# A change to a kernel

A Trainium2 kernel in raw Bass. Each change is traced through the code before it is run; then its result is given, and at the end why.

## The inputs

From the reference program:

~~~python
kernel_name = 'mk_flamingo_gated_d4_seqx_r8_309f21'
~~~

The reference program's inputs, by name, type and shape:

~~~text
x: float32 [2, 512, 128]
ctx_1024: float32 [2, 77, 128]
mask_Bx1xSxS2_if1: int32 [2, 1, 512, 77]
g_xattn: float32 [4]
g_ffn: float32 [4]
L0_xattn_w_sim: float32 [384]
L0_xattn_b_sim: float32 [1]
L0_xattn_W_qv: float32 [512, 128]
L0_xattn_b_qv: float32 [128]
L0_ffn_w1_shared: float32 [128, 512]
L0_ffn_w2_shared: float32 [512, 128]
L0_ffn_w1_routed: float32 [8, 128, 512]
L0_ffn_w2_routed: float32 [8, 512, 128]
L0_ffn_w_router: float32 [128, 8]
L1_xattn_Wq: float32 [128, 1024]
L1_xattn_Wk: float32 [128, 1024]
L1_xattn_Wv: float32 [128, 1024]
L1_xattn_Wo: float32 [1024, 128]
L1_ffn_w1: float32 [512, 128]
L1_ffn_b1: float32 [512]
L1_ffn_w2: float32 [128, 512]
L1_ffn_b2: float32 [128]
L2_xattn_Wq: float32 [128, 128]
L2_xattn_Wk: float32 [128, 128]
L2_xattn_Wv: float32 [128, 128]
L2_xattn_Wo: float32 [128, 128]
L2_xattn_bo: float32 [128]
L2_ffn_w_gate: float32 [512, 128]
L2_ffn_w_up: float32 [512, 128]
L2_ffn_w_down: float32 [128, 512]
L3_xattn_Wq: float32 [128, 128]
L3_xattn_bq: float32 [128]
L3_xattn_Wk: float32 [128, 128]
L3_xattn_bk: float32 [128]
L3_xattn_Wv: float32 [128, 128]
L3_xattn_bv: float32 [128]
L3_ffn_Wr: float32 [128, 8]
L3_ffn_br: float32 [8]
L3_ffn_W1: float32 [8, 128, 512]
L3_ffn_b1: float32 [8, 512]
L3_ffn_W2: float32 [8, 512, 128]
L3_ffn_b2: float32 [8, 128]
~~~

## The kernel

This version passes the check below. Parts that the changes do not touch are left out, as marked.

~~~python
from contextlib import ExitStack
import numpy as np
import concourse.bass as bass
from concourse import mybir
ALU = mybir.AluOpType
ACT = mybir.ActivationFunctionType
F32 = mybir.dt.float32
BF16 = mybir.dt.bfloat16
F32R = mybir.dt.float32r
I32 = mybir.dt.int32
U32 = mybir.dt.uint32
AX = mybir.AxisListType.X
RMAX = bass.bass_isa.ReduceOp.max
RADD = bass.bass_isa.ReduceOp.add
P = 128
B, SEQ, D = 2, 512, 128
TB = SEQ // P
T = B * TB
R = 77
E = 8
FF = 512
C = FF // P
H = 16
HR = H * R
CH = -(-HR // P)
HB = 512 // R
HEADS = [(h, min(h + HB, H)) for h in range(0, H, HB)]
DH1, DH2 = 64, D // H
# ... lines 29 to 42 stand in the diff
    def __init__(self, banks, full, free, keys):
        self.banks, self.full_sems, self.free_sems = banks, full, free
        self.use = {k: (i % len(banks), i // len(banks)) for i, k in enumerate(keys)}
        assert len(self.use) == len(keys)
    def bank(self, key):
        return self.banks[self.use[key][0]]
    def full(self, key):
        return self.full_sems[self.use[key][0]]
    def free(self, key):
        return self.free_sems[self.use[key][0]]
# ... lines 53 to 56 left out
    def filled(self, key):
        return self.full(key), self.use[key][1] + 1
    def freed(self, key):
        return self.free(key), self.use[key][1] + 1
def bank_keys():
    s = ["cb0"]
    o = []
# ... lines 64 to 78 stand in the diff
    s += [("sh", 0, c) for c in range(C)]
    t += [("v2", b, i) for b in range(B) for i in range(len(TCH))]
# ... lines 81 to 88 left out
    for layer in ("L1x", "L2x"):
# ... lines 90 to 108 left out
    t += [("lnT", "L3x", b) for b in range(B)]
    s += [("s3", b) for b in range(B)]
# ... lines 111 to 117 stand in the diff
    return s, t, o
def program(nc, a, out):
    ctx = ExitStack()
    with ctx:
        def sb(name, shape, dt=F32):
            return ctx.enter_context(nc.sbuf_tensor(name, shape, dt))
        def sem(name):
            return ctx.enter_context(nc.semaphore(name))
        x = sb("x", [P, T, D])
        ctx_rows = sb("ctx_rows", [R, B, D])
        ctxT = sb("ctxT", [P, B, R])
        gates = sb("gates", [P, 8])
        simw = sb("simw", [P, 3])
        b_sim = sb("b_sim", [1, 1])
        wqv0 = sb("wqv0", [P, 4, D])
# ... lines 133 to 137 left out
        wqT1 = sb("wqT1", [P, H * DH1 // P, D])
        wkv1 = sb("wkv1", [P, 2, H * DH1])
        wo1 = sb("wo1", [P, H * DH1 // P, D])
# ... lines 141 to 149 left out
        wr3 = sb("wr3", [P, E])
        br3 = sb("br3", [1, E])
        b1_3 = sb("b1_3", [P, E, C])
        ident = sb("ident", [P, P])
        identb = sb("identb", [P, P], BF16)
        ones = sb("ones", [P, P])
        iota8 = sb("iota8", [P, E])
        iotaj = sb("iotaj", [P, NB])
# ... lines 158 to 166 stand in the diff
        n1 = sb("n1", [P, B, CH, D])
# ... lines 168 to 171 left out
        m3 = sb("m3", [P, B * R])
        cb3 = sb("cb3_row", [1, B * R])
# ... lines 174 to 181 left out
        wsc = sb("wsc", [P, 20])
# ... lines 183 to 189 stand in the diff
        att_all = sb("att_all", [P, B * TB * (R + P)])
        att = att_all[:, 0:B * TB * R].rearrange("p (b t r) -> p b t r", b=B, t=TB)
        attT = att_all[0:R, B * TB * R:].rearrange("r (b n) -> r b n", b=B)
# ... lines 193 to 195 left out
        hqT, prodT = hq_prod[:, 0, :, :], hq_prod[:, 1, :, :]
        bat = sb("bat", [P, B, 12])
        wb0 = sb("wb0", [P, B, D])
# ... lines 199 to 210 left out
        pos = sb("pos", [P, K2, T], U32)
        eidf = sb("eidf", [P, NB])
        eid = sb("eid", [P, NB], U32)
        hT = sb("hT", [P, 2, C, TB * P])
        acc = sb("acc", [P, B, TB, D])
# ... lines 216 to 219 left out
        hmax = sb("hmax", [P, B * C + 2])
# ... lines 221 to 227 stand in the diff
        b1s = sb("b1s", [P, B, C])
        pr = sb("pr", [P, 3, HR])
# ... lines 230 to 235 left out
        guT = hqb[:, :, :].rearrange("p c n -> p (c n)").rearrange("p (t c k) -> p t c k", t=T, c=C)
# ... lines 237 to 242 stand in the diff
        w2s = acc[:, :, :, :].rearrange("p b t d -> p b (t d)")
# ... lines 244 to 257 stand in the diff
               hq_prod[:, :, :, :].rearrange("p w b n -> p (w b n)")[:, 0:HR]]
        b2_flat = m1[:, :, :].rearrange("p b n -> p (b n)")[0:1, 0:E * D]
# ... lines 260 to 265 left out
                        [sem(f"{name}{i}_free") for i in range(len(part))], keys)
# ... lines 267 to 275 stand in the diff
            return ld_sem[name], 16 * DMAS[name]
        const_ready = sem("const_ready")
        pool_step = sem("pool_step")
# ... lines 279 to 282 left out
        zero_ready = sem("zero_ready")
        xg_zero = sem("xg_zero")
# ... lines 285 to 300 stand in the diff
        bmax_ready = sem("bmax_ready")
# ... lines 302 to 308 stand in the diff
        p_exp = sem("p_exp")
# ... lines 310 to 322 left out
        x_final = sem("x_final")
# ... lines 324 to 329 stand in the diff
            if n % TB == TB - 1:
                return O.filled((layer, n // TB))
# ... lines 332 to 335 left out
        def _(sp):
            def ld(name, dst, src):
# ... lines 338 to 351 stand in the diff
            ld("l1x", wqT1[:, :, :], a["wqT1"])
            ld("l1x", wo1[:, :, :], a["wo1"])
# ... lines 354 to 357 left out
            ld("l3x", row_bv3[:, :], a["bv3"])
            ld("shared", experts[:, E, 0, :], a["w1_s"])
# ... lines 360 to 366 stand in the diff
            ld("l1f", b2_1[:, :], a["b2_1"].partition_broadcast(P))
            ld("l2f", fw_gu[:, :, :], a["fw_gu"])
# ... lines 369 to 372 left out
            def weights(j):
                if j >= NW:
                    sp.wait_ge(*O.filled(("dn", j - NW)))
                e = sp.value_load(eid[0:1, j:j + 1], min_val=0, max_val=E - 1)
                sp.dma_start(experts[:, j % NW, :, :].rearrange("p w n -> p (w n)"),
# ... lines 378 to 394 stand in the diff
            sp.wait_ge(*O.filled(("L1x", B - 1)))
            ld("l3f", b2_flat, a["b2_3"])
            outr = out.rearrange("b (t p) d -> p (b t) d", p=P)
            for b in range(B):
                sp.wait_ge(x_final, b + 1)
                sp.dma_start(outr[:, b * TB:b * TB + TB, :], x[:, b * TB:b * TB + TB, :]).then_inc(stored, 16)
            sp.wait_ge(stored, 16 * B)
        @block.gpsimd
# ... lines 403 to 422 stand in the diff
            pool.tensor_copy(identb[:, :], ident[:, :]).then_inc(const_ready, 1)
# ... lines 424 to 432 stand in the diff
            def add_bias(layer, bias, gate):
                first = (B + 1) * (layer == "L2x")
# ... lines 435 to 438 left out
                for b in range(B):
                    rows = x[:, b * TB:b * TB + TB, :]
# ... lines 441 to 443 left out
            def weight_totals():
                pool.wait_ge(wstat_ready, 1)
                pool.partition_all_reduce(wall[:, 0:2], wstat[:, 0:2], P, RMAX)
                pool.partition_all_reduce(wall[:, 2:5], wstat[:, 2:5], P, RADD).then_inc(wall_ready, 1)
            def normalise(layer):
                for n in range(T):
                    pool.wait_ge(p_recip, T * (layer == "L2x") + n + 1)
                    v = pr4[n % 4].rearrange("p (h r) -> p h r", h=H)
                    pool.tensor_tensor(v, v, psums[:, n % 4, 1, :].unsqueeze(2).to_broadcast([P, H, R]),
# ... lines 453 to 480 stand in the diff
                act.wait_ge(*ring_.filled(key))
                act.activation(dst, src, ACT.Copy).then_inc(ring_.free(key), 1)
            def copy_chunks(key, dst, c0, c1):
                bank = TR.bank(key)
                act.wait_ge(*TR.filled(key))
# ... lines 486 to 491 left out
                ins.then_inc(TR.free(key), 1)
            def transposed(layer, b):
                copy_out(TR, ("lnT", layer, b), lnTf[:, b * SEQ:b * SEQ + SEQ], TR.bank(("lnT", layer, b))[:, :])
# ... lines 495 to 500 stand in the diff
                for i in range(3):
# ... lines 502 to 507 left out
            for b in range(B):
                act.wait_ge(*S.freed(("sim", b)))
                act.activation(att[:, b, :, :], att[:, b, :, :], ACT.Exp).then_inc(att_exp, 1)
# ... lines 511 to 531 stand in the diff
            act.activation(k3T[:, :], S.bank("k3")[:, 0:B * R], ACT.Identity, bias=b3x[:, 1:2]).then_inc(S.free("k3"), 1)
# ... lines 533 to 566 left out
            def attention(layer, scale):
                base = T * (layer == "L2x")
# ... lines 569 to 623 left out
            for b in range(B):
                act.wait_ge(*S.freed(("s3", b)))
                act.activation(att[:, b, :, :], att[:, b, :, :], ACT.Exp, scale=D ** -0.5).then_inc(att_exp, 1)
# ... lines 627 to 633 stand in the diff
                    key = ("h3", b, c)
                    act.wait_ge(*S.filled(key))
                    act.activation(hT[:, b, c, :], S.bank(key)[:, :], ACT.Relu,
                                   bias=b1s[:, b, c:c + 1]).then_inc(S.free(key), 1)
        @block.tensor
        def _(pe):
            def acquire(ring_, key):
# ... lines 641 to 652 stand in the diff
                bank = acquire(TR, key)[:, :].bitcast(BF16)
                pe.wait_ge(xq_ready, B * (layer == "L2f") + b + 1)
                for t in range(TB):
                    ins = pe.transpose(bank[:, t * P:t * P + P], xqb[:, b * TB + t, :], identb[:, :])
                ins.then_inc(TR.full(key), 1)
# ... lines 658 to 679 left out
            pe.wait_ge(*S.freed("cb0"))
# ... lines 681 to 693 stand in the diff
                    for h in range(h0, h1):
                        p0, c = DH1 * (h // NK1), h % NK1
# ... lines 696 to 701 stand in the diff
                pe.matmul(bank[:, 0:1], ones[:, :], bat[:, b, 2:3], start=True, stop=True)
                for t in range(TB):
# ... lines 704 to 730 stand in the diff
                pe.wait_ge(*S.freed("k3"))
                pe.matmul(bank[:, 0:B * R], w3x[:, 0, :], k3T[:, :], start=True, stop=True)
                pe.matmul(bank[0:1, B * R:2 * B * R], b3x[:, 0:1], k3T[:, :], start=True, stop=True).then_inc(S.full("m3"), 1)
                bank = acquire(S, "v3")
                for b in range(B):
# ... lines 736 to 744 stand in the diff
                    ins = pe.matmul(bank[:, t * E:t * E + E], lnT[:, b * TB + t, :], w_router[:, :], start=True, stop=True)
# ... lines 746 to 751 stand in the diff
            pe.matmul(bank[:, 0:T * E], before[:, :], takenf, start=True, stop=False)
            for i in range(1, T):
                pe.matmul(bank[:, i * E:T * E], onesb[:, :], takenf[:, 0:(T - i) * E], start=False, stop=i == T - 1)
# ... lines 755 to 762 stand in the diff
            pe.matmul(bank[:, B * R:2 * B * R], w2x[:, 2, :], ctxTf, start=True, stop=True).then_inc(S.full("kv2"), 1)
            pe.wait_ge(*loaded("l3x"))
# ... lines 765 to 785 left out
            def group(g):
# ... lines 787 to 793 stand in the diff
                pe.wait_ge(*TR.freed(("xgT", j // 4)))
                pe.wait_ge(w_loaded[j % NW], 16 * (j // NW + 1))
# ... lines 796 to 943 left out
            for b in range(B):
                transpose_rows("L3x", b)
# ... lines 946 to 955 stand in the diff
                pe.wait_ge(att_ready, B + b + 1)
                for t in range(TB):
                    ins = pe.transpose(bank[0:R, t * P:t * P + P], att[:, b, t, :], ident[:, :])
                ins.then_inc(TR.full(("aT3", b)), 1)
            for b in range(B):
# ... lines 961 to 965 left out
                ins.then_inc(O.full(("L3x", b)), 1)
            for b in range(B):
# ... lines 968 to 982 stand in the diff
                    bank = acquire(S, ("h3", b, c))
                    pe.wait_ge(*lnT_done("L3f", b))
                    pe.matmul(bank[:, :], w1s[:, b, c * P:c * P + P], lnTf[:, b * SEQ:b * SEQ + SEQ],
                              start=True, stop=True).then_inc(S.full(("h3", b, c)), 1)
# ... lines 987 to 998 stand in the diff
            steps = [0]
            def step(ins):
# ... lines 1001 to 1023 stand in the diff
                rows = x[:, b * TB:b * TB + TB, :]
                dve.wait_ge(*O.filled(key))
                dve.scalar_tensor_tensor(rows, O.bank(key)[:, :].rearrange("p (t d) -> p t d", t=TB),
                                         G[:, gate:gate + 1], rows, ALU.mult, ALU.add).then_inc(O.free(key), 1)
# ... lines 1028 to 1035 left out
            dve.tensor_scalar(cb0[:, :], S.bank("cb0")[0:1, 0:B * R], b_sim[:, 0:1], None, ALU.add).then_inc(S.free("cb0"), 1)
# ... lines 1037 to 1067 left out
            for b in range(B):
# ... lines 1069 to 1074 stand in the diff
                                  ALU.mult).then_inc(S.free(("hc", b)), 1)
# ... lines 1076 to 1090 stand in the diff
                dve.wait_ge(*S.filled(key))
                dve.tensor_copy(logits[:, b * TB:b * TB + TB, :],
                                S.bank(key)[:, 0:TB * E].rearrange("p (t e) -> p t e", t=TB)).then_inc(S.free(key), 1)
                dve.wait_ge(*S.freed(key))
# ... lines 1095 to 1156 left out
            def add_shared(b):
                key = ("shy", b)
                rows = x[:, b * TB:b * TB + TB, :]
                dve.wait_ge(*O.filled(key))
                dve.scalar_tensor_tensor(rows, O.bank(key)[:, :].rearrange("p (t d) -> p t d", t=TB), G[:, 4:5], rows,
# ... lines 1162 to 1169 stand in the diff
                                                   ALU.mult, ALU.add)
# ... lines 1171 to 1186 left out
            def attention(layer, finish):
                base = T * (layer == "L2x")
# ... lines 1189 to 1221 left out
            for b in range(B):
                rows = ln[:, b * TB:b * TB + TB, :]
# ... lines 1224 to 1243 left out
            for b in range(B):
                key = ("L1f", b)
                q, rows = qtmp[:, b, :, :], x[:, b * TB:b * TB + TB, :]
# ... lines 1247 to 1306 left out
                softmax_out(b, B + b + 1)
# ... lines 1308 to 1321 stand in the diff
                e = dve.value_load(top3i[0:1, b, 0:1], min_val=0, max_val=E - 1)
                dve.tensor_copy(w1s[:, b, :], ex_flat[:, bass.ds(e * (2 * FF), FF)])
# ... lines 1324 to 1326 left out
            for b in range(B):
                rows, key = x[:, b * TB:b * TB + TB, :], ("L3f", b)
# ... lines 1329 to 1331 left out
def layout(i):
    def rows(w, n):
# ... lines 1334 to 1372 left out
~~~

## The check

Each version is built for the chip and then run in the instruction-level simulator with its race detector on. The run must end, and the outputs must be finite and agree with the reference within bounds. A version can fail by a data race, a semaphore race, a deadlock, NaN or inf, wrong values, a read of memory that it has not written, or a refusal by the build. The simulator fills memory that was never written with NaN and refuses most reads of bytes that still belong to an earlier tile.

## Change 1, to the kernel above

~~~diff
--- before.py
+++ after.py
@@ -29,14 +29,14 @@
 NK1 = H * DH1 // P
 K2 = 2
 NB = (SEQ * B * K2 + E * (P - 1)) // P
-NW = E
+NW = 5
+W = D + 4
 GRP = [(g, min(g + 4, NB)) for g in range(0, NB, 4)]
 HALVES = [(h, min(h + 3, half + H // 2)) for half in (0, H // 2) for h in range(half, half + H // 2, 3)]
 TCH = [(c, min(c + 4, CH)) for c in range(0, CH, 4)]
 EPS = 1e-5
 MAGIC = 1.5 * 2.0 ** 23
 MASKED = -(2.0 ** 100)
-GUESS = 1593268703.0
 QP = 127.0
 LAYERS = ["L0x", "L0f", "L1x", "L1f", "L2x", "L2f", "L3x", "L3f"]
 class Ring:
@@ -64,15 +64,18 @@
     t = [("lnT", "L0x", b) for b in range(B)]
     s += [("kv1", 0, i) for i in range(3)]
     s += [("sim", b) for b in range(B)]
-    s += [("hc", b) for b in range(B)]
+    s += ["cw1"]
     t += [("aT0", b) for b in range(B)]
     s += [("hq", b) for b in range(B)]
+    s += [("hc", b) for b in range(B)]
     o += [("L0x", b) for b in range(B)]
+    s += [("kv1", 1, i) for i in range(3)]
     t += [("lnT", "L0f", b) for b in range(B)]
-    s += [("router", b) for b in range(B)]
-    s += [("kv1", 1, i) for i in range(3)]
+    s += [("router", 0)]
+    s += [("m1", i) for i in range(len(HALVES) // 2)]
+    s += [("router", 1)]
     s += ["rank"]
-    s += [("m1", i) for i in range(len(HALVES))]
+    s += [("m1", i) for i in range(len(HALVES) // 2, len(HALVES))]
     s += [("n1T", i) for i in range(len(HALVES))]
     s += ["kv2", "k3", "m3", "v3"]
     t += [("n1", b, i) for b in range(B) for i in range(len(TCH))]
@@ -111,7 +114,6 @@
     t += [("aT3", b) for b in range(B)]
     o += [("L3x", b) for b in range(B)]
     t += [("lnT", "L3f", b) for b in range(B)]
-    s += [("mean", b) for b in range(B)]
     s += [("pick", b) for b in range(B)]
     s += [("h3", b, c) for b in range(B) for c in range(C)]
     o += [("L3f", b) for b in range(B)]
@@ -158,9 +160,9 @@
         before = sb("before", [P, P], BF16)
         onesb = sb("onesb", [P, P], BF16)
         headmask = sb("headmask", [P, H])
-        inv_seq = sb("inv_seq", [P, 1])
         magic = sb("magic", [P, 1])
         G = sb("G", [P, 8])
+        minus_half = sb("minus_half", [P, TB])
         m0 = sb("m0", [P, B, R])
         cb0 = sb("cb0_row", [1, B * R])
         m1 = sb("m1", [P, B, HR])
@@ -183,7 +185,7 @@
         bn = sb("bn", [P, T, 6])
         mv = sb("mv", [P, T, 2])
         rstd = sb("rstd", [P, T])
-        newton = sb("newton", [P, B, 3, TB])
+        var = sb("var", [P, B, TB])
         ln = sb("ln", [P, T, D])
         lnT = sb("lnT", [P, T, P])
         lnTf = lnT[:, :, :].rearrange("p t n -> p (t n)")
@@ -221,7 +223,7 @@
         hall = sb("hall", [P, 2])
         tsc = sb("tsc", [P, 8, T])
         gub = sb("gub", [P, 2, FF], BF16)
-        mean3 = sb("mean3", [P, B])
+        sum3 = sb("sum3", [P, B])
         sc3 = sb("sc3", [1, B, 8])
         top3 = sb("top3", [1, B, 8])
         top3i = sb("top3i", [1, B, 8], U32)
@@ -237,6 +239,7 @@
         qtmp = wqT1[:, :, :].rearrange("p (b t) d -> p b t d", b=B)
         b2s = wb0[0:1, :, :]
         mask = att_all[:, 0:B * TB * R].rearrange("p (n r) -> p n r", r=R).bitcast(I32)
+        cw1 = hqT[0:R, 0, 0:B * D].rearrange("r (b d) -> r b d", b=B)
         q2T = hqT
         o2T = hqT
         w1s = prodT
@@ -244,14 +247,16 @@
         ctxTf = ctxT[:, :, :].rearrange("p b r -> p (b r)")
         ex_flat = experts[:, :, :, :].rearrange("p e w n -> p (e w n)")
         b1_flat = b1_3[:, :, :].rearrange("p e c -> p (e c)")
-        xs = pr[:, :, :].rearrange("p n c -> p (n c)")[:, 0:NB * D].rearrange("p (j d) -> p j d", j=NB)
+        xs = ex_flat[:, NW * 2 * FF:NW * 2 * FF + NB * W].rearrange("p (j d) -> p j d", j=NB)
+        back = xs.bitcast(U32)
         prTf = prT[:, :, :, :].rearrange("p n c k -> p (n c k)")
         xgT = prTf[:, 0:2 * 4 * P].rearrange("p (g n) -> p g n", g=2)
         hb = prTf[:, 2 * 4 * P:2 * 4 * P + 3 * C * P].rearrange("p (n c k) -> p n c k", n=3, c=C)
         gy = ex_flat[:, 0:K2 * T * D].rearrange("p (k t d) -> p k t d", k=K2, t=T)
         ysb = acc[:, 0, :, :]
-        zero = acc[:, 1, 0, :]
-        past = acc[:, 1, 1:3, :].rearrange("p a d -> p (a d)")[:, 0:NB * E].rearrange("p (j e) -> p j e", j=NB)
+        lnk = prTf[:, 0:T * W].rearrange("p (t d) -> p t d", t=T)
+        lnk1 = prTf[:, T * W:2 * T * W].rearrange("p (t d) -> p t d", t=T)
+        past = acc[:, 1, 0:2, :].rearrange("p a d -> p (a d)")[:, 0:NB * E].rearrange("p (j e) -> p j e", j=NB)
         nT = pr[:, 1:1 + B, :]
         pr4 = [pr[:, 0, :], pr[:, 1, :], pr[:, 2, :], att_all[:, 0:HR]]
         v2T = [wkv1[:, :, :].rearrange("p w n -> p (w n)")[:, 0:HR],
@@ -267,9 +272,9 @@
         S = ring("S", banks[0:4], s_keys)
         TR = ring("T", banks[4:6], t_keys)
         O = ring("O", banks[6:8], o_keys)
-        xg = nc.dram_tensor("xg", (NB * P, D), F32, kind="Internal").ap()
-        yg = nc.dram_tensor("yg", (NB * P, D), F32, kind="Internal").ap()
-        DMAS = {"x0": 1, "x1": 1, "ctx": 4, "gates": 2, "l0x": 3, "wk1": 1, "l1x": 3, "l2x": 2, "l3x": 3, "mask": 1,
+        xg = nc.dram_tensor("xg", (NB * P, W), F32, kind="Internal").ap()
+        yt = nc.dram_tensor("yt", (K2 * T * P + NB * P, D), F32, kind="Internal").ap()
+        DMAS = {"x0": 1, "x1": 1, "ctx": 3, "gates": 2, "l0x": 4, "wk1": 1, "l1x": 3, "l2x": 2, "l3x": 3, "mask": 1,
                 "l1f": 4, "l2f": 2, "l3f": 6, "shared": 2}
         ld_sem = {n: sem("loaded_" + n) for n in DMAS}
         def loaded(name):
@@ -285,16 +290,19 @@
         taken_ready = sem("taken_ready")
         pos_ready = sem("pos_ready")
         eid_ready = sem("eid_ready")
-        scattered = sem("scattered")
+        scattered = [sem(f"scattered{i}") for i in range(T // 2)]
         xs_loaded = [sem(f"xs{g}_loaded") for g in range(len(GRP))]
         w_loaded = [sem(f"w{i}_loaded") for i in range(NW)]
         y_stored = [sem(f"y{i}_stored") for i in range(4)]
-        gathered = [sem(f"gathered{t}") for t in range(T)]
+        y_back = [sem(f"y_back{b}") for b in range(B)]
+        rows_copied = sem("rows_copied")
         pen_ready = sem("pen_ready")
         wstat_ready = sem("wstat_ready")
         wall_ready = sem("wall_ready")
         wq_ready = sem("wq_ready")
         ln_ready = sem("ln_ready")
+        var_ready = sem("var_ready")
+        rstd_ready = sem("rstd_ready")
         xq_ready = sem("xq_ready")
         att_exp = sem("att_exp")
         att_ready = sem("att_ready")
@@ -302,7 +310,6 @@
         bmax_all = sem("bmax_all")
         bat_sub = sem("bat_sub")
         bat_exp = sem("bat_exp")
-        prod_ready = sem("prod_ready")
         wb0_ready = sem("wb0_ready")
         gap_ready = sem("gap_ready")
         gap_exp = sem("gap_exp")
@@ -324,6 +331,8 @@
         stored = sem("stored")
         def ln_done(layer, b):
             return ln_ready, 2 * LAYERS.index(layer) + b + 1
+        def var_done(layer, b):
+            return var_ready, 2 * LAYERS.index(layer) + b + 1
         def lnT_done(layer, b):
             return TR.freed(("lnT", layer, b))
         def pT_read(layer, n):
@@ -338,14 +347,10 @@
                 sp.dma_start(dst, src).then_inc(ld_sem[name], 16)
             xr = a["x"].rearrange("b (t p) d -> p (b t) d", p=P)
             ld("x0", x[:, 0:TB, :], xr[:, 0:TB, :])
-            ld("ctx", ctxT[:, :, :], a["ctxT"])
-            ld("ctx", simw[:, :], a["simw"])
             ld("x1", x[:, TB:T, :], xr[:, TB:T, :])
+            ld("l0x", wqv0[:, :, :], a["wqv0"])
             ld("wk1", wkv1[:, 0, :], a["wk1"])
             ld("mask", mask[:, :, :], a["mask"].rearrange("b (t p) r -> p (b t) r", p=P))
-            ld("ctx", ctx_rows[:, :, :], a["ctx_rows"])
-            ld("ctx", b_sim[:, :], a["b_sim"])
-            ld("l0x", wqv0[:, :, :], a["wqv0"])
             ld("l0x", bqv0[:, :], a["bqv0"].partition_broadcast(P))
             ld("l0x", w_router[:, :], a["w_router"])
             ld("l1x", wkv1[:, 1, :], a["wv1"])
@@ -360,7 +365,7 @@
             ld("shared", experts[:, E, 1, :], a["w2_s"])
             sp.wait_ge(zero_ready, 1)
             sp.dma_start(xg.rearrange("(j p) d -> p j d", p=P),
-                         zero.unsqueeze(1).to_broadcast([P, NB, D])).then_inc(xg_zero, 16)
+                         xs[:, :, :]).then_inc(xg_zero, 16)
             ld("l1f", fw1[:, :], a["fw1"])
             ld("l1f", fw2[:, :, :], a["fw2"])
             ld("l1f", fb1[:, :], a["fb1"])
@@ -378,17 +383,22 @@
                              a["w12_0"][bass.ds(e * P, P), :]).then_inc(w_loaded[j % NW], 16)
             sp.wait_ge(eid_ready, 1)
             for j in range(NW):
+                if j > 0:
+                    sp.wait_ge(scattered[j - 1], 16 * 2 * K2)
                 weights(j)
-            sp.wait_ge(scattered, 16 * K2 * T)
-            sp.wait_ge(*TR.filled(("n1", B - 1, len(TCH) - 1)))
             for g, (j0, j1) in enumerate(GRP):
                 sp.dma_start(xs[:, j0:j1, :],
                              xg[j0 * P:j1 * P, :].rearrange("(j p) d -> p j d", p=P)).then_inc(xs_loaded[g], 16)
-            for j in range(NB):
-                if j + NW < NB:
-                    weights(j + NW)
-                sp.wait_ge(*O.freed(("dn", j)))
-                sp.dma_start(yg[j * P:j * P + P, :], ysb[:, j % 4, :]).then_inc(y_stored[j % 4], 16)
+            for j in range(NW, NB):
+                weights(j)
+            sp.wait_ge(*O.filled(("dn", NB - 1)))
+            for i in range(4):
+                sp.wait_ge(y_stored[i], 16 * len(range(i, NB, 4)))
+            for b in range(B):
+                for k in range(K2):
+                    r = k * T * P + b * SEQ
+                    sp.dma_start(gy[:, k, b * TB:b * TB + TB, :],
+                                 yt[r:r + SEQ, :].rearrange("(t p) d -> p t d", p=P)).then_inc(y_back[b], 16)
             sp.wait_ge(*ln_done("L1x", B - 1))
             ld("l3f", experts[:, 0:E, 0, :], a["w1_3"])
             ld("l3f", experts[:, 0:E, 1, :], a["w2_3"])
@@ -403,20 +413,22 @@
         def _(pool):
             pool.dma_start(gates[:, 0:4], a["g_xattn"].partition_broadcast(P)).then_inc(ld_sem["gates"], 16)
             pool.dma_start(gates[:, 4:8], a["g_ffn"].partition_broadcast(P)).then_inc(ld_sem["gates"], 16)
+            pool.memset(minus_half[:, :], -0.5).then_inc(pool_step, 1)
             pool.memset(ident[:, :], 0.0).then_inc(pool_step, 1)
             pool.memset(headmask[:, :], 1.0).then_inc(pool_step, 1)
             pool.memset(ones[:, :], 1.0)
-            pool.memset(inv_seq[:, :], 1.0 / SEQ)
             pool.memset(magic[:, :], MAGIC)
             pool.iota(iota8[:, :], pattern=[[1, E]], base=0, channel_multiplier=0,
                       allow_small_or_imprecise_dtypes=True).then_inc(const_ready, 1)
-            pool.memset(zero, 0.0).then_inc(zero_ready, 1)
-            pool.wait_ge(pool_step, 2)
+            for k, rows in enumerate((lnk, lnk1)):
+                pool.iota(rows[:, :, D:W].bitcast(I32), pattern=[[P, T], [0, W - D]], base=k * T * P,
+                          channel_multiplier=1)
+            pool.wait_ge(pool_step, 3)
             pool.affine_select(out=ident[:, :], in_=ident[:, :], compare_op=ALU.not_equal, fill=1.0,
                                base=0, pattern=[[-1, P]], channel_multiplier=1).then_inc(const_ready, 1)
             pool.affine_select(out=headmask[:, :], in_=headmask[:, :], compare_op=ALU.is_ge, fill=0.0,
                                base=0, pattern=[[-DH2, H]], channel_multiplier=1).then_inc(pool_step, 1)
-            pool.wait_ge(pool_step, 3)
+            pool.wait_ge(pool_step, 4)
             pool.affine_select(out=headmask[:, :], in_=headmask[:, :], compare_op=ALU.is_ge, fill=0.0,
                                base=DH2 - 1, pattern=[[DH2, H]], channel_multiplier=-1).then_inc(const_ready, 1)
             pool.wait_ge(const_ready, 2)
@@ -424,9 +436,19 @@
             pool.iota(iotaj[:, :], pattern=[[1, NB]], base=0, channel_multiplier=0,
                       allow_small_or_imprecise_dtypes=True).then_inc(const_ready, 1)
             pool.memset(onesb[:, :], 1.0).then_inc(pool_step, 1)
-            pool.wait_ge(pool_step, 4)
+            pool.wait_ge(pool_step, 5)
             pool.affine_select(out=before[:, :], in_=onesb[:, :], compare_op=ALU.is_ge, fill=0.0,
                                base=-1, pattern=[[1, P]], channel_multiplier=-1).then_inc(const_ready, 1)
+            def inverse_root(layer):
+                for b in range(B):
+                    pool.wait_ge(*var_done(layer, b))
+                    pool.tensor_tensor(rstd[:, b * TB:b * TB + TB], var[:, b, :], minus_half[:, :],
+                                       ALU.pow).then_inc(rstd_ready, 1)
+            inverse_root("L0x")
+            pool.memset(xs[:, :, :], 0.0).then_inc(pool_step, 1)
+            pool.wait_ge(pool_step, 6)
+            pool.iota(xs[:, :, D:W].bitcast(I32), pattern=[[P, NB], [0, W - D]], base=K2 * T * P,
+                      channel_multiplier=1).then_inc(zero_ready, 1)
             for b in range(B):
                 pool.wait_ge(bmax_ready, b + 1)
                 pool.partition_all_reduce(bat[:, b, 1:2], bat[:, b, 0:1], P, RMAX).then_inc(bmax_all, 1)
@@ -453,28 +475,35 @@
                                        ALU.mult).then_inc(p_ready, 1)
             pool.wait_ge(*loaded("l0x"))
             add_bias("L0x", bqv0, 0)
+            inverse_root("L0f")
             pool.wait_ge(xg_zero, 16)
             pool.wait_ge(pos_ready, 1)
+            pool.wait_ge(rows_copied, B)
             for t in range(T):
-                for k in range(K2):
+                for k, rows in enumerate((lnk, lnk1)):
                     pool.indirect_dma_start(out=xg, out_offset=bass.IndirectOffsetOnAxis(ap=pos[:, k, t:t + 1], axis=0),
-                                            in_=ln[:, t, :], in_offset=None).then_inc(scattered, 16)
-            weight_totals()
-            for i in range(4):
-                pool.wait_ge(y_stored[i], 16 * len(range(i, NB, 4)))
-            for t in range(T):
-                for k in range(K2):
-                    pool.indirect_dma_start(out=gy[:, k, t, :], out_offset=None, in_=yg,
-                                            in_offset=bass.IndirectOffsetOnAxis(ap=pos[:, k, t:t + 1], axis=0)
-                                            ).then_inc(gathered[t], 16)
+                                            in_=rows[:, t, :], in_offset=None).then_inc(scattered[t // 2], 16)
+            for j in range(NB):
+                if j % 4 == 0:
+                    pool.wait_ge(xs_loaded[j // 4], 16)
+                pool.wait_ge(*O.freed(("dn", j)))
+                pool.indirect_dma_start(out=yt, out_offset=bass.IndirectOffsetOnAxis(ap=back[:, j, D:D + 1], axis=0),
+                                        in_=ysb[:, j % 4, :], in_offset=None).then_inc(y_stored[j % 4], 16)
+                if j == 6:
+                    weight_totals()
+            inverse_root("L1x")
             normalise("L1x")
+            inverse_root("L1f")
             for i in range(2):
                 pool.wait_ge(amax_ready, i + 1)
                 pool.partition_all_reduce(hall[:, i:i + 1], hmax[:, B * C + i:B * C + i + 1], P,
                                           RMAX).then_inc(amax_all, 1)
             pool.wait_ge(*loaded("l2x"))
+            inverse_root("L2x")
             add_bias("L2x", bo2, 2)
             normalise("L2x")
+            for layer in ("L2f", "L3x", "L3f"):
+                inverse_root(layer)
         @block.scalar
         def _(act):
             def copy_out(ring_, key, dst, src):
@@ -495,6 +524,9 @@
             def quantised(layer, b):
                 copy_out(TR, ("xqT", layer, b), xqT[:, b * SEQ:b * SEQ + SEQ],
                          TR.bank(("xqT", layer, b))[:, :].bitcast(BF16)[:, 0:SEQ])
+            for name, dst, src in (("ctx", ctxT[:, :, :], a["ctxT"]), ("ctx", simw[:, :], a["simw"]),
+                                   ("ctx", b_sim[:, :], a["b_sim"]), ("l0x", ctx_rows[:, :, :], a["ctx_rows"])):
+                act.dma_start(dst, src).then_inc(ld_sem[name], 16)
             act.wait_ge(*loaded("gates"))
             act.activation(G[:, :], gates[:, :], ACT.Tanh).then_inc(gates_ready, 1)
             def keys_values_1(w):
@@ -511,21 +543,28 @@
                 act.wait_ge(bat_sub, b + 1)
                 act.activation(bat[:, b, 8:12], bat[:, b, 8:12], ACT.Exp,
                                accum_out=bat[:, b, 2:3]).then_inc(bat_exp, 1)
-            def copy_heads(name, dst):
-                for i, (h0, h1) in enumerate(HALVES):
+            def copy_heads(name, dst, first, last):
+                for i in range(first, last):
+                    h0, h1 = HALVES[i]
                     copy_out(S, (name, i), dst[:, :, h0 * R:h1 * R].rearrange("p b (h r) -> p h b r", r=R),
                              S.bank((name, i))[:, 0:(h1 - h0) * B * R].rearrange("p (h b r) -> p h b r", b=B, r=R))
+            copy_out(S, "cw1", cw1[:, :, :], S.bank("cw1")[0:R, 0:B * D].rearrange("r (b d) -> r b d", b=B))
             for b in range(B):
                 copy_out(TR, ("aT0", b), attT[:, b, :], TR.bank(("aT0", b))[0:R, :])
-            for b in range(B):
-                copy_out(S, ("hq", b), hqT[:, b, :], S.bank(("hq", b))[:, :])
-            for b in range(B):
-                transposed("L0f", b)
+            def rows_again(b):
+                act.wait_ge(*ln_done("L0f", b))
+                act.activation(lnk1[:, b * TB:b * TB + TB, 0:D], lnk[:, b * TB:b * TB + TB, 0:D],
+                               ACT.Copy).then_inc(rows_copied, 1)
             keys_values_1(1)
+            transposed("L0f", 0)
+            rows_again(0)
+            copy_heads("m1", m1, 0, len(HALVES) // 2)
+            transposed("L0f", 1)
+            rows_again(1)
             act.wait_ge(gap_ready, 1)
             act.activation(tw[:, 1, :], tw[:, 0, :], ACT.Exp).then_inc(gap_exp, 1)
-            copy_heads("m1", m1)
-            copy_heads("n1T", nT)
+            copy_heads("m1", m1, len(HALVES) // 2, len(HALVES))
+            copy_heads("n1T", nT, 0, len(HALVES))
             copy_out(S, "kv2", kv2T[:, :, :], S.bank("kv2")[:, 0:2 * B * R].rearrange("p (w r) -> p w r", w=2))
             act.wait_ge(*loaded("l3x"))
             act.wait_ge(*S.filled("k3"))
@@ -627,7 +666,10 @@
             for b in range(B):
                 copy_out(TR, ("aT3", b), attT[:, b, :], TR.bank(("aT3", b))[0:R, :])
             for b in range(B):
-                transposed("L3f", b)
+                key = ("lnT", "L3f", b)
+                act.wait_ge(*TR.filled(key))
+                act.activation(lnTf[:, b * SEQ:b * SEQ + SEQ], TR.bank(key)[:, :], ACT.Copy,
+                               accum_out=sum3[:, b:b + 1]).then_inc(TR.free(key), 1)
             for b in range(B):
                 act.wait_ge(pick_ready, b + 1)
                 for c in range(C):
@@ -641,12 +683,12 @@
                 if ring_.reused(key):
                     pe.wait_ge(*ring_.freed_before(key))
                 return ring_.bank(key)
-            def transpose_rows(layer, b):
+            def transpose_rows(layer, b, rows=ln):
                 key = ("lnT", layer, b)
                 bank = acquire(TR, key)
                 pe.wait_ge(*ln_done(layer, b))
                 for t in range(TB):
-                    ins = pe.transpose(bank[:, t * P:t * P + P], ln[:, b * TB + t, :], ident[:, :])
+                    ins = pe.transpose(bank[:, t * P:t * P + P], rows[:, b * TB + t, 0:D], ident[:, :])
                 ins.then_inc(TR.full(key), 1)
             def transpose_quantised(layer, b):
                 key = ("xqT", layer, b)
@@ -681,13 +723,15 @@
             for b in range(B):
                 bank = acquire(S, ("sim", b))
                 pe.wait_ge(*lnT_done("L0x", b))
-                for t in range(TB):
-                    o = bank[:, t * R:t * R + R]
-                    pe.matmul(o, lnT[:, b * TB + t, :], m0[:, b, :], start=True, stop=False)
-                    ins = pe.matmul(o, ones[0:1, :], cb0[:, b * R:b * R + R], start=False, stop=True)
+                pe.matmul(bank[:, 0:TB * R].rearrange("p (t r) -> p t r", t=TB), ones[0:1, :],
+                          cb0[:, b * R:b * R + R].unsqueeze(1).to_broadcast([1, TB, R]), start=True, stop=False)
+                for t in range(TB):
+                    ins = pe.matmul(bank[:, t * R:t * R + R], lnT[:, b * TB + t, :], m0[:, b, :],
+                                    start=False, stop=t == TB - 1)
                 ins.then_inc(S.full(("sim", b)), 1)
-            def per_head(name, w, weight):
-                for i, (h0, h1) in enumerate(HALVES):
+            def per_head(name, w, weight, first, last):
+                for i in range(first, last):
+                    h0, h1 = HALVES[i]
                     key = (name, i)
                     bank = acquire(S, key)
                     pe.wait_ge(*S.freed(("kv1", w, 2)))
@@ -696,6 +740,21 @@
                         ins = pe.matmul(bank[:, (h - h0) * B * R:(h - h0 + 1) * B * R], weight[p0:p0 + DH1, c, :],
                                         kv1T[p0:p0 + DH1, w, c, :], start=True, stop=True)
                     ins.then_inc(S.full(key), 1)
+            pe.wait_ge(*loaded("l0x"))
+            bank = acquire(S, "cw1")
+            for b in range(B):
+                ins = pe.matmul(bank[0:R, b * D:b * D + D], ctxT[:, b, :], wqv0[:, 1, :], start=True, stop=True)
+            ins.then_inc(S.full("cw1"), 1)
+            for b in range(B):
+                bank = acquire(TR, ("aT0", b))
+                pe.wait_ge(att_ready, b + 1)
+                for t in range(TB):
+                    ins = pe.transpose(bank[0:R, t * P:t * P + P], att[:, b, t, :], ident[:, :])
+                ins.then_inc(TR.full(("aT0", b)), 1)
+            for b in range(B):
+                bank = acquire(S, ("hq", b))
+                pe.wait_ge(*TR.freed(("aT0", b)))
+                pe.matmul(bank[:, :], ctx_rows[:, b, :], attT[:, b, :], start=True, stop=True).then_inc(S.full(("hq", b)), 1)
             for b in range(B):
                 bank = acquire(S, ("hc", b))
                 pe.wait_ge(bat_exp, b + 1)
@@ -704,27 +763,19 @@
                     ins = pe.matmul(bank[:, 1:2], ln[:, b * TB + t, :], bat[:, b, 8 + t:9 + t],
                                     start=(t == 0), stop=(t == TB - 1))
                 ins.then_inc(S.full(("hc", b)), 1)
-            for b in range(B):
-                bank = acquire(TR, ("aT0", b))
-                pe.wait_ge(att_ready, b + 1)
-                for t in range(TB):
-                    ins = pe.transpose(bank[0:R, t * P:t * P + P], att[:, b, t, :], ident[:, :])
-                ins.then_inc(TR.full(("aT0", b)), 1)
-            for b in range(B):
-                bank = acquire(S, ("hq", b))
-                pe.wait_ge(*TR.freed(("aT0", b)))
-                pe.matmul(bank[:, :], ctx_rows[:, b, :], attT[:, b, :], start=True, stop=True).then_inc(S.full(("hq", b)), 1)
-            pe.wait_ge(*loaded("l0x"))
+            pe.wait_ge(*S.freed("cw1"))
             for b in range(B):
                 bank = acquire(O, ("L0x", b))
+                for t in range(TB):
+                    pe.matmul(bank[:, t * D:t * D + D], attT[:, b, t * P:t * P + P], cw1[:, b, :],
+                              start=(t == 0), stop=False)
                 pe.wait_ge(wb0_ready, b + 1)
+                for t in range(TB):
+                    pe.matmul(bank[:, t * D:t * D + D], lnT[:, b * TB + t, :], wb0[:, b, :], start=False, stop=False)
                 pe.wait_ge(*S.freed(("hq", b)))
-                pe.wait_ge(prod_ready, b + 1)
-                for t in range(TB):
-                    o = bank[:, t * D:t * D + D]
-                    pe.matmul(o, lnT[:, b * TB + t, :], wb0[:, b, :], start=True, stop=False)
-                    pe.matmul(o, hqT[:, b, t * P:t * P + P], wqv0[:, 1, :], start=False, stop=False)
-                    ins = pe.matmul(o, prodT[:, b, t * P:t * P + P], wqv0[:, 2, :], start=False, stop=True)
+                for t in range(TB):
+                    ins = pe.matmul(bank[:, t * D:t * D + D], prodT[:, b, t * P:t * P + P], wqv0[:, 2, :],
+                                    start=False, stop=t == TB - 1)
                 ins.then_inc(O.full(("L0x", b)), 1)
             def m3_and_v3():
                 bank = acquire(S, "m3")
@@ -736,9 +787,7 @@
                     pe.matmul(bank[0:R, b * D:b * D + D], ctxT[:, b, :], w3x[:, 2, :], start=True, stop=False)
                     ins = pe.matmul(bank[0:R, b * D:b * D + D], ones[0:1, 0:R], row_bv3[:, :], start=False, stop=True)
                 ins.then_inc(S.full("v3"), 1)
-            for b in range(B):
-                transpose_rows("L0f", b)
-            for b in range(B):
+            def router(b):
                 bank = acquire(S, ("router", b))
                 pe.wait_ge(*lnT_done("L0f", b))
                 for t in range(TB):
@@ -746,6 +795,11 @@
                 ins.then_inc(S.full(("router", b)), 1)
             pe.wait_ge(*loaded("l1x"))
             keys_values_1(1)
+            transpose_rows("L0f", 0, lnk)
+            router(0)
+            per_head("m1", 0, wqT1, 0, len(HALVES) // 2)
+            transpose_rows("L0f", 1, lnk)
+            router(1)
             bank = acquire(S, "rank")
             takenf = taken[:, :, :].rearrange("p t e -> p (t e)")
             pe.wait_ge(taken_ready, 1)
@@ -755,8 +809,8 @@
             for t in range(T):
                 ins = pe.matmul(bank[:, T * E:T * E + E], onesb[:, :], taken[:, t, :], start=(t == 0), stop=(t == T - 1))
             ins.then_inc(S.full("rank"), 1)
-            per_head("m1", 0, wqT1)
-            per_head("n1T", 1, wo1)
+            per_head("m1", 0, wqT1, len(HALVES) // 2, len(HALVES))
+            per_head("n1T", 1, wo1, 0, len(HALVES))
             pe.wait_ge(*loaded("l2x"))
             bank = acquire(S, "kv2")
             pe.matmul(bank[:, 0:B * R], w2x[:, 1, :], ctxTf, start=True, stop=True)
@@ -787,7 +841,7 @@
                 bank = acquire(TR, ("xgT", g))
                 pe.wait_ge(xs_loaded[g], 16)
                 for j in range(*GRP[g]):
-                    ins = pe.transpose(bank[:, (j % 4) * P:(j % 4 + 1) * P], xs[:, j, :], ident[:, :])
+                    ins = pe.transpose(bank[:, (j % 4) * P:(j % 4 + 1) * P], xs[:, j, 0:D], ident[:, :])
                 ins.then_inc(TR.full(("xgT", g)), 1)
             def block_up(j):
                 bank = acquire(S, ("bu", j))
@@ -946,10 +1000,11 @@
             for b in range(B):
                 bank = acquire(S, ("s3", b))
                 pe.wait_ge(*lnT_done("L3x", b))
-                for t in range(TB):
-                    o = bank[:, t * R:t * R + R]
-                    pe.matmul(o, lnT[:, b * TB + t, :], m3[:, b * R:b * R + R], start=True, stop=False)
-                    ins = pe.matmul(o, ones[0:1, :], cb3[:, b * R:b * R + R], start=False, stop=True)
+                pe.matmul(bank[:, 0:TB * R].rearrange("p (t r) -> p t r", t=TB), ones[0:1, :],
+                          cb3[:, b * R:b * R + R].unsqueeze(1).to_broadcast([1, TB, R]), start=True, stop=False)
+                for t in range(TB):
+                    ins = pe.matmul(bank[:, t * R:t * R + R], lnT[:, b * TB + t, :], m3[:, b * R:b * R + R],
+                                    start=False, stop=t == TB - 1)
                 ins.then_inc(S.full(("s3", b)), 1)
             for b in range(B):
                 bank = acquire(TR, ("aT3", b))
@@ -968,15 +1023,9 @@
                 transpose_rows("L3f", b)
             pe.wait_ge(*loaded("l3f"))
             for b in range(B):
-                bank = acquire(S, ("mean", b))
-                for t in range(TB):
-                    ins = pe.matmul(bank[:, 0:1], ln[:, b * TB + t, :], inv_seq[:, :],
-                                    start=(t == 0), stop=(t == TB - 1))
-                ins.then_inc(S.full(("mean", b)), 1)
-            for b in range(B):
                 bank = acquire(S, ("pick", b))
-                pe.wait_ge(*S.freed(("mean", b)))
-                pe.matmul(bank[0:1, 0:E], mean3[:, b:b + 1], wr3[:, :], start=True, stop=True).then_inc(S.full(("pick", b)), 1)
+                pe.wait_ge(*lnT_done("L3f", b))
+                pe.matmul(bank[0:1, 0:E], sum3[:, b:b + 1], wr3[:, :], start=True, stop=True).then_inc(S.full(("pick", b)), 1)
             for b in range(B):
                 pe.wait_ge(pick_ready, b + 1)
                 for c in range(C):
@@ -987,12 +1036,12 @@
             for b in range(B):
                 bank = acquire(O, ("L3f", b))
                 pe.wait_ge(*S.freed(("h3", b, C - 1)))
-                for t in range(TB):
-                    o = bank[:, t * D:t * D + D]
+                pe.matmul(bank[:, :].rearrange("p (t d) -> p t d", t=TB), ones[0:1, :],
+                          b2s[:, b, :].unsqueeze(1).to_broadcast([1, TB, D]), start=True, stop=False)
+                for t in range(TB):
                     for c in range(C):
-                        pe.matmul(o, hT[:, b, c, t * P:t * P + P], w2s[:, b, c * P:c * P + P],
-                                  start=(c == 0), stop=False)
-                    ins = pe.matmul(o, ones[0:1, :], b2s[:, b, :], start=False, stop=True)
+                        ins = pe.matmul(bank[:, t * D:t * D + D], hT[:, b, c, t * P:t * P + P], w2s[:, b, c * P:c * P + P],
+                                        start=False, stop=t == TB - 1 and c == C - 1)
                 ins.then_inc(O.full(("L3f", b)), 1)
         @block.vector
         def _(dve):
@@ -1001,23 +1050,17 @@
                 steps[0] += 1
                 ins.then_inc(dve_step, 1)
                 dve.wait_ge(dve_step, steps[0])
-            def normalise(layer, b, ready=True):
+            def normalise(layer, b, out=ln):
                 for t in range(b * TB, b * TB + TB):
                     ins = dve.bn_stats(bn[:, t, :], x[:, t, :])
                 step(ins)
                 for t in range(b * TB, b * TB + TB):
                     ins = dve.bn_aggr(mv[:, t, :], bn[:, t, :])
                 step(ins)
-                y, sq = rstd[:, b * TB:b * TB + TB], newton[:, b, 2, :]
-                dve.tensor_scalar(newton[:, b, 1, :], mv[:, b * TB:b * TB + TB, 1], EPS, -0.5, ALU.add, ALU.mult)
-                step(dve.tensor_scalar(newton[:, b, 0, :], mv[:, b * TB:b * TB + TB, 1], EPS, 0.5, ALU.add, ALU.mult))
-                step(dve.tensor_scalar(y.bitcast(I32), newton[:, b, 0, :].bitcast(I32), -0.5, GUESS, ALU.mult, ALU.add))
-                for _ in range(3):
-                    step(dve.tensor_tensor(sq, y, y, ALU.mult))
-                    step(dve.tensor_tensor(sq, sq, newton[:, b, 1, :], ALU.mult))
-                    step(dve.scalar_tensor_tensor(y, sq, 1.5, y, ALU.add, ALU.mult))
+                dve.tensor_scalar(var[:, b, :], mv[:, b * TB:b * TB + TB, 1], EPS, None, ALU.add).then_inc(var_ready, 1)
+                dve.wait_ge(rstd_ready, var_done(layer, b)[1])
                 for t in range(b * TB, b * TB + TB):
-                    ins = dve.tensor_scalar(ln[:, t, :], x[:, t, :], mv[:, t, 0:1], rstd[:, t:t + 1],
+                    ins = dve.tensor_scalar(out[:, t, 0:D], x[:, t, :], mv[:, t, 0:1], rstd[:, t:t + 1],
                                             ALU.subtract, ALU.mult)
                 ins.then_inc(ln_ready, 1)
             def update(key, b, gate, src=None):
@@ -1069,6 +1112,11 @@
                 softmax_out(b, b + 1)
             dve.wait_ge(*loaded("l0x"))
             for b in range(B):
+                key = ("hq", b)
+                dve.wait_ge(*S.filled(key))
+                dve.tensor_tensor(prodT[:, b, :], S.bank(key)[:, :], lnTf[:, b * SEQ:b * SEQ + SEQ],
+                                  ALU.mult).then_inc(S.free(key), 1)
+            for b in range(B):
                 dve.wait_ge(*S.filled(("hc", b)))
                 step(dve.reciprocal(bat[:, b, 3:4], S.bank(("hc", b))[:, 0:1]))
                 dve.tensor_scalar(bat[:, b, 4:5], S.bank(("hc", b))[:, 1:2], bat[:, b, 3:4], None,
@@ -1076,15 +1124,11 @@
                 dve.wait_ge(*S.freed(("hc", b)))
                 dve.scalar_tensor_tensor(wb0[:, b, :], wqv0[:, 3, :], bat[:, b, 4:5], wqv0[:, 0, :], ALU.mult,
                                          ALU.add).then_inc(wb0_ready, 1)
-            for b in range(B):
-                dve.wait_ge(*S.freed(("hq", b)))
-                dve.tensor_tensor(prodT[:, b, :], hqT[:, b, :], lnTf[:, b * SEQ:b * SEQ + SEQ],
-                                  ALU.mult).then_inc(prod_ready, 1)
             dve.wait_ge(gates_ready, 1)
             for b in range(B):
                 dve.wait_ge(biased, b + 2)
                 update(("L0x", b), b, 0)
-                normalise("L0f", b)
+                normalise("L0f", b, lnk)
             dve.wait_ge(const_ready, 6)
             for b in range(B):
                 key = ("router", b)
@@ -1162,8 +1206,8 @@
                                          ALU.mult, ALU.add).then_inc(O.free(key), 1)
                 dve.wait_ge(*O.freed(key))
             def combine(b):
+                dve.wait_ge(y_back[b], 16 * K2)
                 for t in range(b * TB, b * TB + TB):
-                    dve.wait_ge(gathered[t], 16 * K2)
                     step(dve.scalar_tensor_tensor(x[:, t, :], gy[:, 0, t, :], pw[:, 0, t:t + 1], x[:, t, :],
                                                   ALU.mult, ALU.add))
                     ins = dve.scalar_tensor_tensor(x[:, t, :], gy[:, 1, t, :], pw[:, 1, t:t + 1], x[:, t, :],
@@ -1308,14 +1352,12 @@
             for b in range(B):
                 update(("L3x", b), b, 3)
                 normalise("L3f", b)
-            for b in range(B):
-                dve.wait_ge(*S.filled(("mean", b)))
-                dve.tensor_copy(mean3[:, b:b + 1], S.bank(("mean", b))[:, 0:1]).then_inc(S.free(("mean", b)), 1)
             dve.wait_ge(*loaded("l3f"))
             for b in range(B):
                 key = ("pick", b)
                 dve.wait_ge(*S.filled(key))
-                dve.tensor_tensor(sc3[:, b, :], S.bank(key)[0:1, 0:E], br3[:, :], ALU.add).then_inc(S.free(key), 1)
+                dve.scalar_tensor_tensor(sc3[:, b, :], S.bank(key)[0:1, 0:E], 1.0 / SEQ, br3[:, :], ALU.mult,
+                                         ALU.add).then_inc(S.free(key), 1)
                 dve.wait_ge(*S.freed(key))
                 step(dve.max(top3[:, b, :], sc3[:, b, :]))
                 step(dve.max_index(top3i[:, b, :], top3[:, b, :], sc3[:, b, :]))
~~~

### Trace

1. The diff, in order.
 - Constants: NW goes from 8 to 5, W=132 is new, GUESS goes.
 - `bank_keys`: "cw1" added, "hc" after "hq", kv1 1 before the routers, m1 split around router 1, "mean" removed.
 - Buffers: `minus_half`, `var`, `sum3` added. `inv_seq`, `newton`, `mean3` removed.
 - Views: `cw1` in hqT, `xs`/`back` in ex_flat, `lnk`/`lnk1` in prT, `past` moved, `zero` removed.
 - DRAM: xg is W wide, and `yt` replaces `yg`. DMAS has ctx 3 and l0x 4.
 - Semaphores: four `scattered`, `y_back`, `rows_copied`, `var_ready`, `rstd_ready`. `prod_ready` and `gathered` go.
 - SP: load order, xg clearing from xs, weights, xs loads, readback from yt.
 - Pool: iotas, `inverse_root`, scatters of lnk rows, result scatter by `back`.
 - ACT: four loads, cw1 copy, `rows_again`, split m1, summing L3f copy.
 - PE: bias-first accumulation, cw1, reordered L0x and routers. DVE: new normalise, hq product from PSUM, combine, pick.

2. Sizes. NB = (2048+1016)//128 = 23. `xs` starts at 5*1024 = 5120 and holds 23*132 = 3036 elements, ending at 8156. The shared expert begins at `experts[:, E` = 8192, so there is no overlap. Weight slots 0..4 end at 5120. `gy` covers 0..2048, slots 0 and 1. `lnk` is 0..1056 and `lnk1` 1056..2112; `hb` already reaches 1024+1536 = 2560 in prTf. `past` needs 184 of 256. The declaration of `experts` is left out, but its existing use at index E and over `0:E` needs nine slots.

3. Load counts. ctx gets ctxT, simw, b_sim from ACT: 48 = 16*3. l0x gets wqv0, bqv0, w_router from SP and ctx_rows from ACT: 64 = 16*4. Both waits ask for the total, so mixing queues is harmless. PE reads ctx_rows and wqv0 after `pe.wait_ge(*loaded("l0x"))`. This closes for the printed readers.

4. Pool start. `pool_step` counts minus_half, ident, headmask = 3, then headmask affine 4, onesb 5, xs memset 6. The waits are 3, 4, 5, 6, and each equals every increment issued so far. Could xs iota meet the memset on other cores? The Trainium skill's GPSIMD page warns that consecutive Pool instructions are no barrier between cores; `pool.wait_ge(pool_step, 6)` stands between them, and partitions match anyway. minus_half is covered by the wait for 3. The lnk iotas carry no increment, but on each core they precede the ident affine, whose const_ready is among the two that `const_ready, 2` needs.

5. Does the DVE/Pool exchange deadlock? DVE increments var_ready and waits `rstd_ready` at 2*layer+b+1. Pool runs L0x, L0f, L1x, L1f, L2x, L2f, L3x, L3f, with b = 0, 1 in each: 1, 2, …, 16. Before L0x Pool waits only on itself. L0f stands after `add_bias("L0x")`, whose `biased` DVE needs first. L1x follows the block scatters, as combine does. L2x stands before `add_bias`, which must not touch x until the layer norm has read it. var is rewritten only after DVE has passed the rstd wait; rstd is rewritten only after a later DVE var increment, behind the reads in ln. Closed.

6. S ring, four banks, from cb0=0: kv1_0 1-3, sim banks 0,1, cw1 2, hq 3,0, hc 1,2, kv1_1 3,0,1, router0 2, m1[0..2] 3,0,1, router1 2, rank 3, m1[3..5] 0,1,2. PE acquires in exactly this order. Could a consumer block? Router1 needs router0 freed by DVE, done before DVE waits router1. Rank needs m1[0] freed by ACT, which copies it before lnT L0f 1. ACT then waits gap_ready from DVE, after it has copied lnT L0f 0 and 1, which the routers need, so DVE can reach it; rank, on PE, comes before m1[3].

7. PSUM accumulation. L0x starts only with `start=(t == 0)`; t=1..3 write other columns. By the Trainium skill's PSUM page the first flag clears bits over the whole bank, so later columns overwrite and then accumulate. The bias-first matmuls write 308 or 512 columns with one start, and all later ones add. The cw1 form is also correct algebra: att times (ctx_rows Wq) replaces (att ctx) Wq, provided ctxT is the transposed ctx_rows, as its use suggests.

8. hqT reuse. cw1 uses 256 of hqT's first 512 elements on 77 partitions; ACT writes it once, and PE reads it after `S.freed("cw1")`. prodT reads lnTf, which the PE's hq matmul follows. ACT's L0f overwrite waits for PE transposes, issued after the L0x matmuls and after DVE's ln_done, itself after prodT.

9. Scatter. lnk columns come from DVE, lnk1's from `rows_again`, after ln_done. Pool waits `rows_copied, B`, `pos_ready`, `xg_zero`. scattered[t//2] receives 2*2 DMAs = 64; SP waits 64 on 0..3 at j=1..4, so all are in before xs is reloaded. That also orders xg_zero's read of xs before the reload, and lnk reads before xgT/hb overwrite prT, since those need xs_loaded.

10. Return path. Token row index is k*1024+t*128+p; padding is 2048+j*128+p. Every yt row is named once, and the first 2048 are all written. At j=0, 12, 20 Pool waits xs_loaded[0], [3], [5], then O.freed(dn j). SP waits totals: 23 blocks give 6,6,6,5 times 16. Is gy free? dn 22 filled means PE has finished with slots 0 and 1. The two y_back loads total 32, the amount combine waits. l3f overwrites xs and gy only after L1x's norm, past y_stored and combine. Small integers as fp32 bits are not NaN, and PE transposes only `0:D`.

11. Weights with NW=5: j=5 waits dn 0, j=22 waits dn 17; w_loaded[2] then reaches 16*5 for j=22, agreeing with `j // NW + 1`. SP no longer waits for O.freed; its xs loads, which Pool's scatter waits for, are issued before the weights of j = NW and up, and `weights(j)` waits for the earlier block dn j-NW, so no cycle forms with Pool's scatter. `weight_totals()` at j==6 waits wstat_ready; its producer's place lies in left-out lines, and so does the ysb writer's wait.

12. Pick. ACT's accum_out sums lnT over 512 rows per feature into sum3. PE waits lnT_done, and DVE scales by 1/SEQ: the old mean. Nothing needs "mean" any more.

13. Legality. Pool reads only SBUF in `ALU.pow`; the Trainium skill does not say whether Pool has that operation. prodT reads one PSUM and one SBUF input, which is allowed. DMAs from ACT are plain copies, and indirect ones stay on Pool.

14. The riskiest new access is xs, both zero source and reload target with embedded indices; `sp.wait_ge(scattered[j - 1], 16 * 2 * K2)` closes it. Residual doubt is the pow operation and the hidden place of wstat_ready. No failure follows from the printed lines, so a pass is forecast.

Verdict before the run: it passes the check (chance of passing: 76 in 100).

### Result

The version passed the check. It also gave the right result on a Trainium2 chip.

## Why change 1 passed

A near version failed with a semaphore race:

~~~text
SemaphoreRace: SP (I-99) waits for semaphore $141 scattered >= 48, which can be met by Pool (I-548) (incremented it to 16), Pool (I-551) (incremented it to 32), Pool (I-554) (incremented it to 48) and also by Pool (I-587) (incremented it to 224), Pool (I-590) (incremented it to 240), Pool (I-593) (incremented it to 256): on hardware the wait may pass after either.
~~~

From that version to this one (the hunks that bear on the fault; 6 others are left out):

~~~diff
--- before.py
+++ after.py
@@ -292,5 +291,5 @@
         pos_ready = sem("pos_ready")
         eid_ready = sem("eid_ready")
-        scattered = sem("scattered")
+        scattered = [sem(f"scattered{i}") for i in range(T // 2)]
         xs_loaded = [sem(f"xs{g}_loaded") for g in range(len(GRP))]
         w_loaded = [sem(f"w{i}_loaded") for i in range(NW)]
@@ -386,7 +385,6 @@
             for j in range(NW):
                 if j > 0:
-                    sp.wait_ge(scattered, 16 * 3 * j)
+                    sp.wait_ge(scattered[j - 1], 16 * 2 * K2)
                 weights(j)
-            sp.wait_ge(scattered, 16 * K2 * T)
             for g, (j0, j1) in enumerate(GRP):
                 sp.dma_start(xs[:, j0:j1, :],
@@ -482,5 +483,5 @@
                 for k, rows in enumerate((lnk, lnk1)):
                     pool.indirect_dma_start(out=xg, out_offset=bass.IndirectOffsetOnAxis(ap=pos[:, k, t:t + 1], axis=0),
-                                            in_=rows[:, t, :], in_offset=None).then_inc(scattered, 16)
+                                            in_=rows[:, t, :], in_offset=None).then_inc(scattered[t // 2], 16)
             for j in range(NB):
                 if j % 4 == 0:
~~~

The delicate place is the semaphore handshake around Pool's 16 indirect scatters (T = 8, K2 = 2). SP waits part-way through them to pace its weight loads.

The near version put all 16 on one `scattered` and waited `sp.wait_ge(scattered, 16 * 3 * j)`. At j = 1 that is 48. The message says 48 can be met by Pool I-548, I-551 and I-554, and also by I-587, I-590 and I-593, which carry the count to 256. The deciding rule, in the message, is that a wait must not be reachable through other increments that are ordered neither after the wait nor after the increments it counts. The Trainium skill's DMA page gives the ground: DMAs are not ordered against each other across the DMA engines, and DMAs in flight that share a semaphore can fill each other's count.

Here `.then_inc(scattered[t // 2], 16)` gives each of four semaphores two t and two k: 4 × 16 = 64. `sp.wait_ge(scattered[j - 1], 16 * 2 * K2)` asks for 64, the whole total, so only all four scatters together can meet it. With NW = 5, j = 1 to 4 covers all four semaphores.

These waits also replace the removed `sp.wait_ge(scattered, 16 * K2 * T)`, so they alone hold the loads from xg into xs behind every scatter. In the near version that full wait still stood, so its early waits likely disturbed only pacing; its chip outcome is not run.

The trace in hindsight. The forecast was right. One sentence of step 10 is false: `yt` has 2048 + 2944 = 4992 rows, and the 23 blocks name only 2944 of them, none twice, so 2048 padding rows are never named. This is harmless, because SP reads back only the first 2048 rows. Step 9 decided it: 2*2 DMAs make 64 on each semaphore, and SP waits for 64 on all four before xs is reloaded; step 14 named that line. The trace used the count for data ordering and did not ask whether a part-way wait could be met by a later scatter, the fault the near version shows.

The result settles step 13's doubt about `ALU.pow` on Pool, which was built, simulated and right on the chip. Step 11's doubts about `wstat_ready` and the ysb writer rested on left-out lines; the simulator run raised no fault there. Step 3 closed only for printed readers, and step 7 guessed from use that ctxT is ctx_rows transposed, which the right values support.

To carry over. When a change waits part-way through a series of DMAs, check that each wait asks for the full total of a semaphore that only the awaited DMAs raise, or that every other increment is ordered after the wait or after the awaited increments; a partial count on a shared semaphore can be met by later ones that are ordered after neither.
